# A change to a kernel

A Trainium2 kernel in raw Bass. Each change is traced through the code before it is run; then its result is given, and at the end why.

## The inputs

From the reference program:

~~~python
kernel_name = 'mk_perceiver_d1_seqx_r2_a6c956'
~~~

The reference program's inputs, by name, type and shape:

~~~text
x: float32 [8, 64, 512]
ctx_1024: float32 [8, 1601, 512]
L0_xattn_Wq: float32 [512, 512]
L0_xattn_bq: float32 [512]
L0_xattn_Wk: float32 [512, 512]
L0_xattn_bk: float32 [512]
L0_xattn_Wv: float32 [512, 512]
L0_xattn_bv: float32 [512]
L0_xattn_ln_gamma: float32 [512]
L0_xattn_ln_beta: float32 [512]
L0_attn_q_weight: float32 [512, 16, 32]
L0_attn_v_weight: float32 [512, 16, 32]
L0_attn_out_w: float32 [512, 512]
L0_attn_out_b: float32 [512]
L0_ffn_w_q: float32 [512, 512]
L0_ffn_w_k: float32 [512, 512]
L0_ffn_w_gate: float32 [512, 64]
L0_ffn_value_experts: float32 [8, 8, 512, 64]
L0_ffn_output_experts: float32 [8, 8, 64, 512]
~~~

## The kernel

This version passes the check below. Parts that the changes do not touch are left out, as marked.

~~~python
from contextlib import ExitStack
from math import sqrt
import concourse.bass as bass
from concourse import mybir
F32 = mybir.dt.float32
F32R = mybir.dt.float32r
BF16 = mybir.dt.bfloat16
ALU = mybir.AluOpType
ACT = mybir.ActivationFunctionType
AX_X = mybir.AxisListType.X
P = 128
MASKED = -1e30
LN_EPS = 1e-5
def perceiver_block(nc, a, out):
    B, S, D = a["x"].shape
    T = a["ctx_1024"].shape[1]
    N = B * S
# ... lines 18 to 24 left out
    D1 = D // H1
    H2 = 8
    D2 = D // H2
    NE = 8
    NG = S // 16
    INV1 = 1.0 / sqrt(D1)
# ... lines 31 to 33 left out
    assert (N, D, KC, NT, CH, NG) == (512, 512, 4, 4, 3, 4) and 0 < REM < P
    with ExitStack() as ctx:
        def sb(name, shape, dt=F32):
            return ctx.enter_context(nc.sbuf_tensor(name, shape, dt))
        def sem(name):
            return ctx.enter_context(nc.semaphore(name))
# ... lines 40 to 42 left out
        xres = sb("xres", [P, NT, D])
        xn = sb("xn", [P, NT, D])
        qT = sb("qT", [P, KC, N])
        g32 = sb("g32", [P, KC, D])
        mb = sb("mb", [P, KC, D])
        wk = sb("wk", [P, KC, D])
        kv = sb("kv", [P, B, D])
        sx = sb("sx", [P, B, D])
        wvh = sb("wvh", [P, KC, D], F32R)
        wvl = sb("wvl", [P, KC, D], F32R)
        gh = sb("gh", [P, KC, D], F32R)
        gl = sb("gl", [P, KC, D], F32R)
        par = sb("par", [P, 3, D])
        psum_tmp = sb("psum_tmp", [P, D])
        bq = sb("bq", [P, KC])
        ident = sb("ident", [P, P])
        identb = sb("identb", [P, P], BF16)
        headmask = sb("headmask", [P, P])
        samepos = sb("samepos", [P, 8])
        apart = sb("apart", [P, 8])
        rowrec = sb("rowrec", [P, KC, 4 * NG])
        causal = sb("causal", [P, 4 * P], BF16)
        neghalf = sb("neghalf", [P, S])
        cb = sb("cb", [P, KC, P])
        scol = sb("scol", [P, KC, 4 * B])
        halves = sb("halves", [P, 48])
        hm4 = sb("hm4", [P, 4])
        which = sb("which", [P, 32])
        batch_of = sb("batch_of", [P, B])
        ones = sb("ones", [P, 1])
        blank = sb("blank", [P, D], BF16)
        expo = sb("expo", [P, NT])
        stats = sb("stats", [P, NT, 6])
        mv = sb("mv", [P, NT, 2])
# ... lines 77 to 91 left out
        wg_raw = raw[:, 8, :].rearrange("p (k n) -> p k n", n=P)
        wg_hi = hi[:, 8, :].rearrange("p (k n) -> p k n", n=P)
        wg_lo = lo[:, 8, :].rearrange("p (k n) -> p k n", n=P)
        sxf = sx[:, :, :].rearrange("p b d -> p (b d)")
        vv = sxf[:, 0:NG * H1 * (D1 + 1)].rearrange("p (g h d) -> p g h d", g=NG, h=H1)
# ... lines 97 to 100 left out
        o_buf = [mb, qT]
        gm_rows = nc.dram_tensor("gm_rows", [H2 * NE, N], F32).ap()
        ering = sxf[:, 2112:2112 + 2 * D].rearrange("p (r n) -> p r n", r=2)
        gateT = sxf[:, 3136:3136 + N]
        gsc = raw[:, 11, :].rearrange("p (r n) -> p r n", r=2)
        gates = gsc[:, 0, :]
        gsel = gsc[:, 1, :]
        gm = sxf[:, 3648:3648 + NT * H2 * NE]
        tie = sb("tie", [P, NT * H2 * NE])
        gmax = sb("gmax", [P, NT * H2])
        ps = ctx.enter_context(nc.psum_tensor("ps", [P, 8, 512], F32))
        acc, mir = ps[:, 0:3, :], ps[:, 3:6, :]
        bank = [ps[:, n, :] for n in range(8)]
        ld_x, ld_qv, ld_wq, ld_wv, ld_wk, ld_par, ld_beta = (sem(s) for s in ("ld_x", "ld_qv", "ld_wq", "ld_wv", "ld_wk", "ld_par", "ld_beta"))
        ld_ctx = [sem(f"ld_ctx{c}") for c in range(CH + 1)]
        ld_first, ld_second = sem("ld_first"), sem("ld_second")
        first_hi, first_lo = sem("first_hi"), sem("first_lo")
        ld_bk, ld_bv, ld_wv2, ld_wg = (sem(s) for s in ("ld_bk", "ld_bv", "ld_wv2", "ld_wg"))
        ld_w = [sem("ld_w0"), sem("ld_w1")]
        consts, bfconst, blank_set = sem("consts"), sem("bfconst"), sem("blank_set")
        c_mm, c_done, ld_bq = sem("c_mm"), sem("c_done"), sem("ld_bq")
        s_stats, s_aggr, s_var, s_rstd, s_norm = (
            [sem(f"{s}{n}") for n in range(4)] for s in ("s_stats", "s_aggr", "s_var", "s_rstd", "s_norm"))
        xT_mm, xT_hi, xT_lo = sem("xT_mm"), sem("xT_hi"), sem("xT_lo")
        w_hi, w_lo, wq_low = sem("w_hi"), sem("w_lo"), sem("wq_low")
        q_mm, q_done = sem("q_mm"), sem("q_done")
        ctx_hi, ctx_lo, ctx_sum, sum_out = (sem(s) for s in ("ctx_hi", "ctx_lo", "ctx_sum", "sum_out"))
        gram_mm, cr_act, cr_dve, g_up, mir_mm, g_add, gt_mm, gh_done, gl_done = (
            sem(s) for s in ("gram_mm", "cr_act", "cr_dve", "g_up", "mir_mm", "g_add", "gt_mm", "gh_done", "gl_done"))
        m_mm, m_done, kv_mm, kv_done = (sem(s) for s in ("m_mm", "m_done", "kv_mm", "kv_done"))
        half_ones, s_mm, srow_done, sT_mm, s_done, r_mm, pick_done = (
            sem(s) for s in ("half_ones", "s_mm", "srow_done", "sT_mm", "s_done", "r_mm", "pick_done"))
        bk_near, rk_near, rv_sum, right_near, rb_done, r2_mm, r2_dve, r2_act = (
            sem(s) for s in ("bk_near", "rk_near", "rv_sum", "right_near", "rb_done", "r2_mm", "r2_dve", "r2_act"))
        att_mm, y_done, xb_done, z_done, x1_done, ob_done = (
            sem(s) for s in ("att_mm", "y_done", "xb_done", "z_done", "x1_done", "ob_done"))
        qq_done, vv_mm, vv_done, samepos_done = (sem(s) for s in ("qq_done", "vv_mm", "vv_done", "samepos_done"))
        d_mm, d_add, d_exp, sqb_mm, row_done, d_rec, nv_mm, nv_done, vv_ones = (
            sem(s) for s in ("d_mm", "d_add", "d_exp", "sqb_mm", "row_done", "d_rec", "nv_mm", "nv_done", "vv_ones"))
        lg_mm, mx_done, nm_done, e_done, eT_mm, eT_done = (
            sem(s) for s in ("lg_mm", "mx_done", "nm_done", "e_done", "eT_mm", "eT_done"))
        pT_mm, pT_hi, pT_lo, op_mm, x2_done = (sem(s) for s in ("pT_mm", "pT_hi", "pT_lo", "op_mm", "x2_done"))
        k_done, wg_hi_done, wg_lo_done, gl_mm, gT_done, gl2_mm, ge_done, g_step, gm_done = (
            sem(s) for s in ("k_done", "wg_hi_done", "wg_lo_done", "gl_mm", "gT_done", "gl2_mm", "ge_done", "g_step", "gm_done"))
        gmT_mm, gmT_done, gm_stored = (sem(s) for s in ("gmT_mm", "gmT_done", "gm_stored"))
        ld_rep = [sem("ld_rep0"), sem("ld_rep1")]
        v_zero, v_mm, v_gated, v_added = (sem(s) for s in ("v_zero", "v_mm", "v_gated", "v_added"))
        e_rec, e_scaled, num_mm, oT_done = (sem(s) for s in ("e_rec", "e_scaled", "num_mm", "oT_done"))
        o_mul, o_hi, o_lo, out_mm, fin, st_out = (sem(s) for s in ("o_mul", "o_hi", "o_lo", "out_mm", "fin", "st_out"))
        block = ctx.enter_context(nc.Block())
        W_Q1, W_OUT, W_Q2, W_K2, W_VE, W_OE = 0, 1, 2, 3, 4, 4 + NE
# ... lines 152 to 154 left out
        def half(h):
            return slice(4 * h, 4 * h + 4)
        def parts(e):
            return NT * (e + 1) if e < 2 else 2 * NT + e - 1
        def of_tile(i):
            return slice(i * P, (i + 1) * P)
        def by_batch(t):
            return t.rearrange("p k (b q) -> p k b q", q=S)
        def vq_bank():
            return bank[7][:, 2 * P:3 * P]
        def num_tile(i):
            pair_of_banks = ps[:, 2 * (i // 2):2 * (i // 2) + 2, 2 * P * (i % 2):2 * P * (i % 2) + 2 * P]
            return pair_of_banks.rearrange("p b (k q) -> p k b q", q=S)
        def chunk(c):
            return (slice(ROWS * c, ROWS * c + ROWS), P) if c < CH else (slice(CH * ROWS, CH * ROWS + 1), REM)
# ... lines 170 to 189 left out
        def head_block(t, c, j):
            return t[D1 * j:D1 * j + D1, D1 * c:D1 * c + D1]
        def by_head_of(t):
            return t.rearrange("p (c j d) -> p c j d", j=4, d=D1)
        def spread_heads(t):
            return t[:, 0:P].rearrange("p (c d) -> p c d", d=D1).unsqueeze(2).broadcast_to([P, KC, 4, D1])
        near_heads = headmask[:, :].rearrange("p (j d) -> p j d", d=D1).unsqueeze(1).broadcast_to([P, KC, 4, D1])
# ... lines 197 to 201 left out
        def by_tile(t):
            return t.rearrange("p (c j d) -> p c j d", j=4, d=D1)
        def near4(rows):
            return hm4[rows, :].unsqueeze(1).unsqueeze(3).broadcast_to([rows.stop - rows.start, KC, 4, D1])
        def pair(n):
            return slice(2 * P * n, 2 * P * n + 2 * P)
        def near_heads_of(c):
            return kv[:, 2 * c:2 * c + 2, :].rearrange("p k n -> p (k n)")
        def near_bank(j):
            return (1, 2, 4, 5)[j]
        def num_bank(c, g):
            return ((0, 3), (6, 7), (4, 5), (1, 2))[c][g // 2]
        def num_heads(c):
            pairs = ps[:, 0:4:3, :] if c == 0 else ps[:, num_bank(c, 0):num_bank(c, 0) + 2, :]
            return pairs[:, :, 0:8 * (D1 + 1)].rearrange("p k (h d) -> p k h d", d=D1 + 1)
        def turn_bank(c):
            return bank[3 * (c % 2)]
# ... lines 219 to 229 left out
        def _(sp):
# ... lines 231 to 244 left out
            sp.dma_start(mb[:, :, :], blocks(a["WqT"])).then_inc(ld_wq, 16)
# ... lines 246 to 255 left out
            sp.dma_start(beta, a["beta"].rearrange("(o d) -> o d", o=1).broadcast_to([P, D])).then_inc(ld_beta, 16)
# ... lines 257 to 262 left out
            sp.dma_start(left[0:64, :], a["bk"].rearrange("(o d) -> o d", o=1).broadcast_to([64, D])).then_inc(ld_bk, 16)
            sp.dma_start(right, a["bv"].rearrange("(o d) -> o d", o=1).broadcast_to([P, D])).then_inc(ld_bv, 16)
# ... lines 265 to 267 left out
            for t, name in ((gamma, "gamma"), (out_b, "out_b")):
                sp.dma_start(t, a[name].rearrange("(o d) -> o d", o=1).broadcast_to([P, D])).then_inc(ld_par, 16)
# ... lines 270 to 273 left out
            sp.wait_ge(wg_hi_done, 1)
            sp.dma_start(wg_raw[:, :, 0:H2 * NE], blocks(a["wg"])).then_inc(ld_wg, 16)
# ... lines 276 to 283 left out
            def load_gates(e):
                rows = gm_rows.rearrange("(k hh e) n -> hh e k n", hh=2, e=NE)
                for hh in range(2):
                    sp.dma_start(gate_rep[e % 2][hh * D2:(hh + 1) * D2, :, :],
                                 rows[hh, e].unsqueeze(0).broadcast_to([D2, KC, N])).then_inc(ld_rep[e % 2], 16)
# ... lines 289 to 309 left out
        def _(pool):
            pool.memset(ident[:, :], 0.0).then_inc(consts, 1)
            pool.memset(identb[:, :], 0.0).then_inc(consts, 1)
            pool.memset(headmask[:, :], 1.0).then_inc(consts, 1)
            pool.memset(causal[:, :], 0.0).then_inc(consts, 1)
            pool.memset(ones[:, :], 1.0).then_inc(consts, 1)
# ... lines 316 to 318 left out
            pool.memset(expo[:, :], -0.5).then_inc(consts, 1)
            pool.memset(neghalf[:, :], -0.5).then_inc(consts, 1)
            tie4 = tie[:, :].rearrange("p (g e) -> p g e", e=NE)
            for e in range(NE):
                pool.memset(tie4[:, :, e], float(NE - e)).then_inc(consts, 1)
            pool.wait_ge(consts, 7 + NE)
            for m in (ident, identb):
                pool.affine_select(out=m[:, :], in_=m[:, :], compare_op=ALU.not_equal, fill=1.0, base=0,
                                   pattern=[[-1, P]], channel_multiplier=1).then_inc(consts, 1)
            hm = headmask[:, :].rearrange("p (h d) -> p h d", d=D1)
            pool.affine_select(out=hm, in_=hm, compare_op=ALU.is_ge, fill=0.0, base=0,
                               pattern=[[-D1, 4], [0, D1]], channel_multiplier=1).then_inc(consts, 1)
            pool.wait_ge(consts, 10 + NE)
            pool.affine_select(out=hm, in_=hm, compare_op=ALU.is_ge, fill=0.0, base=D1 - 1,
                               pattern=[[D1, 4], [0, D1]], channel_multiplier=-1).then_inc(consts, 1)
# ... lines 334 to 351 left out
                        pool.wait_ge(ctx_lo, b * 4 + c + 1)
                    pool.tensor_tensor(psum_tmp[0:k, :], (raw[:, 0, :] if t == 1 else psum_tmp[0:k, :]), raw[0:k, t, :],
                                       ALU.add).then_inc(ctx_sum, 1)
                    n += 1
            def masks():
                cz = causal[:, :].rearrange("p (r j) -> p r j", j=S)
                for n, (fill, base, step) in enumerate(((MASKED, -S, -1), (0.0, -S, 0), (MASKED, 0, -1))):
                    if n:
                        pool.wait_ge(bfconst, n)
                    pool.affine_select(out=cz, in_=cz, compare_op=ALU.is_ge, fill=fill, base=base,
                                       pattern=[[0, 2 * KC], [step, S]], channel_multiplier=1).then_inc(bfconst, 1)
            for i in range(NT):
                rstd_of(0, i)
            sums(0, True)
            with pool.Fori(1, B) as b:
                sums(b, False)
            masks()
            pool.wait_ge(s_norm[0], NT)
            pool.wait_ge(ld_beta, 16)
            pool.wait_ge(sum_out, B)
            for i in range(NT):
                pool.tensor_tensor(xres[:, i, :], xres[:, i, :], beta[:, :], ALU.add).then_inc(xb_done, 1)
            for i in range(3):
                rstd_of(1, i)
                rstd_of(2, i)
            def add_out_b(i):
                if i == 0:
                    pool.wait_ge(ld_par, 32)
                pool.wait_ge(s_norm[2], i + 1)
                pool.tensor_tensor(xres[:, i, :], xres[:, i, :], out_b[:, :], ALU.add).then_inc(ob_done, 1)
            for i in range(3):
                add_out_b(i)
            rstd_of(1, 3)
            rstd_of(2, 3)
            add_out_b(3)
            pool.wait_ge(kv_mm, B)
            pool.memset(wg_raw[:, :, H2 * NE:P], 0.0).then_inc(wg_hi_done, 1)
            for i in range(NT):
                rstd_of(3, i)
            pool.wait_ge(nv_mm, KC)
# ... lines 392 to 402 left out
        def _(act):
# ... lines 404 to 445 left out
            def m_copy(b, ms=range(KC)):
                for m in ms:
                    act.wait_ge(m_mm, b * 4 + m + 1)
                    act.activation(mb[:, m, :], bank[6 + m % 2][:, :], ACT.Copy).then_inc(m_done, 1)
# ... lines 450 to 454 left out
            act.activation(wvh[:, :, :], mb[:, :, :], ACT.Copy).then_inc(w_hi, 1)
# ... lines 456 to 488 left out
            def w_high(n, slot, count):
                act.wait_ge(ld_w[slot], 16 * count)
# ... lines 491 to 510 left out
            def group_spread(n):
                act.wait_ge(r2_mm, n + 1)
                src = group_bank(n).rearrange("p (m d) -> p m d", d=D1)
                dst = kv[:, groups[n][0]:groups[n][1], :].rearrange("p b (c j d) -> p (b c) j d", j=4, d=D1)
                for j in range(4):
                    act.activation(dst[:, :, j, :], src, ACT.Copy, scale=headmask[:, D1 * j:D1 * j + 1]).then_inc(r2_act, 1)
# ... lines 517 to 541 left out
            def nearness(c):
                act.wait_ge(d_add, 2 * c + 2)
                act.activation(near_heads_of(c), near_heads_of(c), ACT.Exp, scale=2.0 * INV1).then_inc(d_exp, 1)
            def values_out(g):
                act.wait_ge(vv_mm, g + 1)
                act.activation(vv[:, g, :, 0:D1], vv_bank(g)[:, :].rearrange("p (h d) -> p h d", d=D1), ACT.Copy,
                               scale=INV1).then_inc(vv_done, 1)
            def near_high(c):
                act.wait_ge(pT_mm, c + 1)
                act.activation(natural(wvh[:, c, :]), grouped(turn_bank(c)[:, :]), ACT.Copy).then_inc(pT_hi, 1)
# ... lines 552 to 555 left out
            w_high(W_Q2, 0, 2)
# ... lines 557 to 561 left out
            act.wait_ge(wg_hi_done, 1)
            act.activation(wg_hi, wg_raw, ACT.Copy).then_inc(wg_hi_done, 1)
# ... lines 564 to 567 left out
            def exps(u):
# ... lines 569 to 571 left out
                for s in range(H2):
                    act.activation(ering[:, u % 2, s * S:(s + 1) * S], bank[u % 2][:, s * S:(s + 1) * S], ACT.Exp,
# ... lines 574 to 615 left out
        def _(pe):
            def value_query_products():
                pe.wait_ge(ld_qv, 16)
                pe.wait_ge(ld_w[0], 16)
                for c in range(KC):
                    for k in range(KC):
                        for j in range(4):
                            cols = slice(c * P + D1 * j, c * P + D1 * j + D1)
                            mm = pe.matmul(head_block(vq_bank(), c, j), raw[:, k, cols], g32[:, k, cols], start=(k == 0), stop=(k == KC - 1),
                                           skip_group_check=True)
# ... lines 626 to 635 left out
            def first_transposes(part):
                if part == 0:
                    pe.wait_ge(consts, 11 + NE)
# ... lines 639 to 660 left out
            def gram(b, first, between=None):
                second = isinstance(b, int) and b == 1
                for c in range(CH + 1):
# ... lines 664 to 666 left out
                    for t in range(r.start, r.stop):
# ... lines 668 to 714 left out
                        mm = pe.matmul(mir[:, 1, :], w, lb, start=start, stop=stop, skip_group_check=True)
                    mm.then_inc(gram_mm, 1)
            def mirror(b):
# ... lines 718 to 720 left out
                blk = lambda row, n: row[:, n * P:(n + 1) * P]
                c01 = cross[:, 2, :]
                for m, row in enumerate(((blk(c01, 0), blk(c01, 2), blk(c2, 0)),
                                         (blk(c01, 3), blk(c2, 1), blk(c3, 1)),
                                         (blk(c2, 2), blk(c3, 2), blk(c01, 1), blk(c3, 3)))):
                    for n, src in enumerate(row):
                        mm = pe.transpose(mir[:, m, n * P:(n + 1) * P], src, ident[:, :])
                mm.then_inc(mir_mm, 1)
            def g_transposes(b):
                pe.wait_ge(g_add, b * 5 + 5)
                for n, (row, col) in enumerate(((3, 0), (0, 1), (0, 2), (1, 2), (1, 3), (2, 3))):
                    mm = pe.transpose(mir[:, n // 4, (n % 4) * P:(n % 4 + 1) * P], g32[:, row, col * P:(col + 1) * P], ident[:, :])
                mm.then_inc(gt_mm, 1)
            def m_part(b, m, first):
# ... lines 735 to 744 left out
                for k in range(KC):
                    rows = slice(m * P, (m + 1) * P)
# ... lines 747 to 749 left out
            def kv_part(b, cs=range(KC)):
                if cs.start == 0:
                    pe.wait_ge(m_done, b * 4 + 4)
                for c in cs:
                    for k in range(KC):
                        for j in range(4):
                            cols = slice(c * P + D1 * j, c * P + D1 * j + D1)
                            mm = pe.matmul(head_block(bank[6], c, j), wk[:, k, cols], mb[:, k, cols],
# ... lines 758 to 760 left out
            def last_kv_part():
                b = B - 1
                for k in range(KC):
# ... lines 764 to 766 left out
                    for c in range(KC):
                        for j in range(4):
                            cols = slice(c * P + D1 * j, c * P + D1 * j + D1)
                            pe.matmul(head_block(bank[6], c, j), wk[:, k, cols], mb[:, k, cols],
                                      start=(k == 0 and c == 0), stop=False, skip_group_check=True)
                for c in range(KC):
                    for j in range(4):
                        cols = slice(c * P + D1 * j, c * P + D1 * j + D1)
                        mm = pe.matmul(head_block(bank[6], c, j), left[:, cols], right_of(b)[:, cols],
                                       start=False, stop=True, skip_group_check=True)
# ... lines 777 to 784 left out
            def run_in():
                pe.wait_ge(blank_set, 1)
# ... lines 787 to 812 left out
            def turn_sums():
                pe.wait_ge(srow_done, 1)
                for k in range(KC):
                    mm = pe.transpose(bank[7][:, k * P:(k + 1) * P], srow[:, k * P:(k + 1) * P], ident[:, :])
# ... lines 817 to 827 left out
            def group_corrections(n):
# ... lines 829 to 835 left out
                pe.matmul(group_bank(n), ident[:, :], kv[:, first:end, 0:P], start=True, stop=False, skip_group_check=True)
                pe.wait_ge(rb_done, end)
                at = group_bank(n).rearrange("p (b m) -> p b m", m=P)
                for c in range(KC):
                    for j in range(4):
                        cols = slice(c * P + D1 * j, c * P + D1 * j + D1)
                        mm = pe.matmul(at[D1 * j:D1 * j + D1, :, D1 * c:D1 * c + D1], left[:, cols], raw[:, 4 + first:4 + end, cols],
                                       start=False, stop=True, skip_group_check=True)
                mm.then_inc(r2_mm, 1)
            def attend(i):
# ... lines 846 to 857 left out
                for c in range(KC):
                    for b in (2 * i, 2 * i + 1):
                        cols = slice(c * P, (c + 1) * P)
                        p0 = S * (b % 2)
                        mm = pe.matmul(att_bank(i)[p0:p0 + S, cols], qT[:, c, b * S:(b + 1) * S], kv[:, b, cols],
# ... lines 863 to 883 left out
            def transposes_1(i):
                pe.wait_ge(s_norm[2], i + 1)
                for k in range(KC):
                    mm = pe.transpose(bank[xT_bank(1, k)][:, i * P:(i + 1) * P], xn[:, i, k * P:(k + 1) * P], ident[:, :])
                    if i % 2:
                        mm.then_inc(xT_mm, 1)
            def half_norms(c):
                pe.wait_ge(qq_done, c + 1)
                for g in range(NG):
                    col = c % 2 * NG * 4 + g
                    mm = pe.matmul(norm_bank(c)[:, col:col + 3 * NG + 1:NG], xn[:, c, g * P:(g + 1) * P],
                                   headmask[:, :].rearrange("p (h d) -> p h d", d=D1)[:, :, 0], start=True, stop=True)
                if c % 2:
                    mm.then_inc(sqb_mm, 1)
            def project_1(n, cs):
                for c in cs:
                    if n == 0:
                        pe.wait_ge(y_done, (3, 2, 0, 4)[c])
                    for k in range(KC):
                        if c == 0:
                            pe.wait_ge(xT_lo, KC + KC * n + k + 1)
                        cols = slice(c * P, (c + 1) * P)
# ... lines 906 to 926 left out
            def distances(p):
# ... lines 928 to 930 left out
                for cg in range(2):
                    for j in range(4):
                        row = slice(D1 * j, D1 * j + D1)
                        other = xn[row, 2 * p:2 * p + 2, :].rearrange("p c (g s n) -> p (c g) s n", s=2, n=S)[:, :, cg, :]
                        pe.matmul(ps[S * cg:S * cg + S, near_bank(j), :], neghalf[row, :], other, start=True, stop=False,
                                  skip_group_check=True)
                pe.wait_ge(q_done, KC + 2 * p + 2)
                for c in range(2):
                    for g in range(NG):
                        for cg in range(2):
                            tok = slice(g * P + S * cg, g * P + S * cg + S)
                            for j in range(4):
                                row = slice(D1 * j, D1 * j + D1)
                                dst = ps[S * cg:S * cg + S, near_bank(j), c * 2 * P + g * S:c * 2 * P + g * S + S]
                                mm = pe.matmul(dst, qT[row, 2 * p + c, tok], qT[row, 2 * p + c, tok], start=False, stop=True,
                                               skip_group_check=True)
                mm.then_inc(d_mm, 1)
            def head_values(g):
                if g < 2:
                    pe.wait_ge(qq_done, g + 3)
                if g == 2:
                    pe.wait_ge(row_done, 1)
                if g == 3:
                    pe.wait_ge(vv_done, 2)
                for c in range(KC):
# ... lines 956 to 984 stand in the diff
            project_1(1, range(3, KC))
            half_norms(2)
            head_values(0)
            half_norms(3)
            head_values(1)
# ... lines 990 to 1004 stand in the diff
                    pe.wait_ge(gmT_done, 1)
                else:
                    pe.wait_ge(eT_done, u - 1)
                for s in range(KC):
                    mm = pe.transpose(bank[2 + u % 2][:, s * P:(s + 1) * P], ering[:, u % 2, s * P:(s + 1) * P], ident[:, :])
                mm.then_inc(eT_mm, 1)
            def out_part(i, ks):
                for k in ks:
                    pe.wait_ge(pT_lo, k + 1)
                    rows = slice(i * P, (i + 1) * P)
                    mm = three(pe, out_bank(i)[:, :], wvh[:, k, rows], wvl[:, k, rows], hi[:, 4 + k, :], lo[:, 4 + k, :],
                               k == 0, k == KC - 1)
                if k == KC - 1:
                    mm.then_inc(op_mm, 1)
            pe.wait_ge(w_lo, 4)
            out_part(0, (0, 1))
            turn_values(2)
            turn_values(3)
# ... lines 1023 to 1030 left out
            def turn_gates():
                pe.wait_ge(gT_done, 1)
                ne = H2 * NE
                for i in range(NT):
                    mm = pe.transpose(bank[1][:, i * ne:(i + 1) * ne], gateT[0:ne, i * P:(i + 1) * P], ident[0:ne, 0:ne])
                mm.then_inc(gl2_mm, 1)
            def queries(c, h):
                if h == 0:
                    pe.wait_ge(x2_done, c + 1)
                for k in range(KC):
                    if c == 0:
                        pe.wait_ge(xT_lo, pair_base(2, h) + k + 1)
                    cols = slice(c * P, (c + 1) * P)
# ... lines 1044 to 1047 left out
            def keys(c):
                for k in range(KC):
                    cols = slice(c * P, (c + 1) * P)
# ... lines 1051 to 1060 left out
            pe.wait_ge(wg_lo_done, 1)
            for k in range(KC):
                mm = three(pe, bank[0][:, :], wg_hi[:, k, :], wg_lo[:, k, :], gh[:, k, :], gl[:, k, :], k == 0, k == KC - 1)
# ... lines 1064 to 1071 left out
            def logits_2(i):
                if i == 0:
# ... lines 1074 to 1076 left out
                    pe.wait_ge(bfconst, 3)
                if i == 2:
                    pe.wait_ge(e_done, 2 * H2)
                pe.matmul(bank[i % 2][:, :], identb[:, :], causal[:, :], start=True, stop=False, skip_group_check=True)
            def logits_of_heads(i):
                for n in range(4):
                    if i == 0 and n == KC - 1:
                        pe.wait_ge(k_done, KC)
                    for b in range(2):
                        tok = slice(i * P + b * S, i * P + b * S + S)
                        for hh in range(2):
                            j = slice(D2 * hh, D2 * hh + D2)
                            mm = pe.matmul(bank[i % 2][j, n * P + b * S:n * P + b * S + S], qT[j, n, tok], mb[j, n, tok],
                                           start=False, stop=(n == 3 and b == 1), skip_group_check=True)
                mm.then_inc(lg_mm, 1)
            def turn_gm():
                pe.wait_ge(gm_done, 1)
                ne = H2 * NE
                for i in range(NT):
                    mm = pe.transpose(bank[2][0:ne, i * P:(i + 1) * P], gm[:, i * ne:(i + 1) * ne], ident[:, :])
                mm.then_inc(gmT_mm, 1)
            def value_block(e, i):
                if e:
                    pe.wait_ge(v_gated, e * NT + i - 3)
                for k in range(KC):
                    rows = slice(i * P, (i + 1) * P)
# ... lines 1103 to 1105 left out
            def weigh(i):
# ... lines 1107 to 1109 left out
                for n in range(4):
                    for b in range(2):
                        row = slice(b * S, b * S + S)
                        col = 2 * P * (i % 2) + n * S
                        for hh in range(2):
                            mm = pe.matmul(bank[2 * (i // 2) + b][hh * D2:(hh + 1) * D2, col:col + S], vals[row, i, 2 * n + hh, :],
                                           kv[row, i, n * P + hh * S:n * P + hh * S + S], start=True, stop=True, skip_group_check=True)
# ... lines 1117 to 1134 left out
            def output_products(e):
                pe.wait_ge(w_lo, e + (7 + NE))
                bh, bl = ((wvh, wvl), (gh, gl))[e % 2]
                for i in range(NT):
# ... lines 1139 to 1147 left out
                    for k in range(KC):
                        rows = slice(i * P, (i + 1) * P)
# ... lines 1150 to 1158 left out
        def _(dve):
# ... lines 1160 to 1166 left out
            def norm_back(n, i):
                src = xn if n == 1 else xres
                dve.wait_ge(s_rstd[n], i + 1)
                dve.tensor_scalar(xn[:, i, :], src[:, i, :], mv[:, i, 0:1], rstd[:, i:i + 1],
                                  ALU.subtract, ALU.mult).then_inc(s_norm[n], 1)
            def xT_low(n, ks=range(KC)):
                for k in ks:
                    dve.wait_ge(xT_hi, KC * (n + n // 2) + k + 1)
                    dve.tensor_tensor(gl[:, k, :], bank[xT_bank(n, k)][:, :], gh[:, k, :].bitcast(F32), ALU.subtract).then_inc(xT_lo, 1)
            def query_copy(k):
                dve.wait_ge(q_mm, k + 1)
                dve.tensor_scalar(qT[:, k, :], bank[6 + k % 2][:, :], bq[:, k:k + 1], INV1, ALU.add, ALU.mult).then_inc(q_done, 1)
            def ctx_low(b, c):
                r, k = chunk(c)
                dve.wait_ge(ctx_hi, b * 4 + c + 1)
                dve.tensor_tensor(lo[0:k, r, :], raw[0:k, r, :], hi[0:k, r, :].bitcast(F32), ALU.subtract).then_inc(ctx_lo, 1)
# ... lines 1183 to 1203 left out
            def gl_lower(b):
                dve.wait_ge(gh_done, b * 3 + 1)
                dve.tensor_tensor(lower(glf), mir[:, 0:2, :].rearrange("p m n -> p (m n)")[:, 0:6 * P].rearrange("p (m n) -> p m n", m=3),
                                  lower(ghf).bitcast(F32), ALU.subtract).then_inc(gl_done, 1)
            def gl_upper(b):
                dve.wait_ge(g_add, b * 5 + 5)
                dve.wait_ge(gh_done, b * 3 + 3)
                dve.tensor_tensor(upper(glf, 5 * P), upper(g32f, 5 * P), upper(ghf, 5 * P).bitcast(F32), ALU.subtract).then_inc(gl_done, 1)
                dve.tensor_tensor(last_block(glf), last_block(g32f), last_block(ghf).bitcast(F32), ALU.subtract).then_inc(gl_done, 1)
# ... lines 1213 to 1215 left out
            def kv_spread(b):
                dve.wait_ge(kv_mm, b + 1)
                dve.tensor_tensor(by_head_of(kv[:, b, :]), spread_heads(bank[6]), near_heads, ALU.mult).then_inc(kv_done, 1)
            def sum_copy(b):
                dve.wait_ge(ctx_sum, b * NADD + NADD)
                dve.tensor_scalar(sx[:, b, :], psum_tmp[:, :], 1.0, None, ALU.mult).then_inc(sum_out, 1)
            def first_low(c, t):
# ... lines 1223 to 1227 left out
                dve.tensor_tensor(lo[:, r, :], raw[:, r, :], hi[:, r, :].bitcast(F32), ALU.subtract
                                  ).then_inc(first_lo if t < ROWS - 1 else ctx_lo, 1)
            dve.memset(blank[:, :], 0.0).then_inc(blank_set, 1)
# ... lines 1231 to 1244 left out
            def wq_part(ks, done):
                dve.tensor_tensor(wvl[:, ks, :], mb[:, ks, :], wvh[:, ks, :].bitcast(F32), ALU.subtract).then_inc(done, 1)
            dve.wait_ge(w_hi, 1)
            wq_part(slice(0, 3), wq_low)
            xT_low(0, (2, 3))
            wq_part(slice(3, 4), w_lo)
# ... lines 1251 to 1261 left out
            dve.tensor_tensor(wvl[:, :, :], wv_raw, wvh[:, :, :].bitcast(F32), ALU.subtract).then_inc(w_lo, 1)
# ... lines 1263 to 1265 left out
            dve.tensor_tensor(gl[:, :, :], g32[:, :, :], gh[:, :, :].bitcast(F32), ALU.subtract).then_inc(gl_done, 3)
            dve.tensor_reduce(samepos[:, :], ident[:, :].rearrange("p (m q) -> p q m", q=8), AX_X, ALU.add).then_inc(samepos_done, 1)
            dve.wait_ge(samepos_done, 1)
            dve.tensor_scalar(apart[:, :], samepos[:, :], 1.0, -MASKED, ALU.subtract, ALU.mult).then_inc(samepos_done, 1)
            dve.tensor_reduce(hm4[:, :], ident[:, :].rearrange("p (n j) -> p j n", j=4), AX_X, ALU.add).then_inc(pick_done, 1)
            dve.tensor_reduce(which[:, :], ident[:, :].rearrange("p (n j) -> p n j", j=4), AX_X, ALU.add).then_inc(pick_done, 1)
# ... lines 1272 to 1294 left out
            def w_low(n, slot):
                dve.wait_ge(w_hi, n + 3)
                dve.tensor_tensor(lo[:, half(slot), :], raw[:, half(slot), :], hi[:, half(slot), :].bitcast(F32),
                                  ALU.subtract).then_inc(w_lo, 1)
# ... lines 1299 to 1302 left out
            top, low = slice(0, 64), slice(64, P)
            dve.tensor_tensor(by_tile(left[top, :]), by_tile(left[top, :]), near4(top), ALU.mult).then_inc(bk_near, 1)
            dve.wait_ge(r_mm, 1)
            dve.wait_ge(ld_bv, 16)
            dve.scalar_tensor_tensor(out=right[top, :], in0=right[top, :], scalar=0.5 * T, in1=bank[0][top, :],
                                     op0=ALU.mult, op1=ALU.add).then_inc(rv_sum, 1)
            dve.tensor_tensor(by_tile(left[low, :]), by_tile(bank[0][low, :]), near4(low), ALU.mult).then_inc(rk_near, 1)
            dve.wait_ge(rv_sum, 1)
            dve.wait_ge(pick_done, 3)
            dve.tensor_tensor(by_tile(right), by_tile(right), near4(slice(0, P)), ALU.mult).then_inc(right_near, 1)
            w_low(W_Q1, 0)
            def group_spread(n):
                dve.wait_ge(r2_mm, n + 1)
                for b in range(groups[n][0], groups[n][1]):
                    m = b - groups[n][0]
                    dve.tensor_tensor(by_head_of(kv[:, b, :]), spread_heads(group_bank(n)[:, m * P:(m + 1) * P]), near_heads,
                                      ALU.mult).then_inc(r2_dve, 1)
            def last_gl_low():
                dve.wait_ge(gh_done, B * 3 - 1)
                dve.tensor_tensor(upper(glf, 5 * P), upper(g32f, 5 * P), upper(ghf, 5 * P).bitcast(F32), ALU.subtract).then_inc(gl_done, 1)
                dve.tensor_tensor(last_block(glf), last_block(g32f), last_block(ghf).bitcast(F32), ALU.subtract).then_inc(gl_done, 1)
                dve.wait_ge(gh_done, B * 3)
                dve.tensor_tensor(lower(glf), mir[:, 0:2, :].rearrange("p m n -> p (m n)")[:, 0:6 * P].rearrange("p (m n) -> p m n", m=3),
                                  lower(ghf).bitcast(F32), ALU.subtract).then_inc(gl_done, 1)
            def part1_out(i):
# ... lines 1328 to 1335 left out
                dve.scalar_tensor_tensor(out=z[:, i, :], in0=xn[:, i, :], scalar=mv[:, i, 0:1], in1=gamma[:, :],
                                         op0=ALU.subtract, op1=ALU.mult).then_inc(z_done, 1)
            def part1_residual(i):
# ... lines 1339 to 1341 left out
                dve.scalar_tensor_tensor(out=xres[:, i, :], in0=z[:, i, :], scalar=rstd[:, i:i + 1], in1=xres[:, i, :],
                                         op0=ALU.mult, op1=ALU.add).then_inc(x1_done, 1)
                dve.wait_ge(x1_done, i + 1)
                norm_front(2, i)
            def xT_pair_low(n, h, ks):
                for k in ks:
                    dve.wait_ge(xT_hi, pair_base(n, h) + k + 1)
                    dve.tensor_tensor(gl[:, k, pair(h)], bank[xT_bank(n, k)][:, pair(h)], gh[:, k, pair(h)].bitcast(F32),
                                      ALU.subtract).then_inc(xT_lo, 1)
# ... lines 1351 to 1369 left out
            dve.wait_ge(consts, 11 + NE)
            dve.tensor_tensor(by_head_of(cb[:, :, :].rearrange("p k n -> p (k n)")), spread_heads(vq_bank()), near_heads,
                              ALU.mult).then_inc(c_done, 1)
            dve.memset(vv[:, :, :, D1:D1 + 1], 1.0).then_inc(vv_ones, 1)
            w_low(W_OUT, 1)
            def row_part(m):
                dve.wait_ge(sqb_mm, m + 1)
                if m == 0:
                    dve.wait_ge(kv_mm, B)
                    dve.wait_ge(samepos_done, 2)
                dve.scalar_tensor_tensor(out=row_terms[:, 2 * m:2 * m + 2, :, :, :].rearrange("p c j g q -> p (c j g) q"),
                                         in0=norm_bank(2 * m)[:, 0:2 * NG * 4].unsqueeze(2).broadcast_to([P, 2 * NG * 4, 8]), scalar=-0.5,
                                         in1=apart[:, :].unsqueeze(1).broadcast_to([P, 2 * NG * 4, 8]),
                                         op0=ALU.mult, op1=ALU.add).then_inc(row_done, 1)
            def near_add(c):
                dve.wait_ge(d_mm, c // 2 + 1)
                dve.wait_ge(row_done, c // 2 + 1)
                for m in range(2):
                    row = row_terms[:, c, 2 * m:2 * m + 2, :, :].rearrange("p j g q -> p (j g) q").unsqueeze(2).broadcast_to([P, 2 * NG, 8, 8])
                    dve.tensor_tensor(near_heads_of(c)[:, 4 * P * m:4 * P * m + 4 * P].rearrange("p (h s q) -> p h s q", s=8, q=8),
                                      ps[:, near_bank(2 * m):near_bank(2 * m) + 2, pair(c % 2)].rearrange("p j (g s q) -> p j g s q", s=8, q=8),
# ... lines 1391 to 1401 stand in the diff
                                  ALU.subtract).then_inc(pT_lo, 1)
            row_part(0)
            near_add(0)
            near_add(1)
# ... lines 1406 to 1422 stand in the diff
                    dve.wait_ge(e_done, H2 * (u - 1))
                segments = bank[u % 2][:, :].rearrange("p (s n) -> p s n", n=S)
                dve.tensor_reduce(rz[:, u % 2, :], segments, AX_X, ALU.max).then_inc(mx_done, 1)
                dve.wait_ge(mx_done, u + 1)
                dve.tensor_scalar(negmax[:, u % 2, :], rz[:, u % 2, :], -1.0, None, ALU.mult).then_inc(nm_done, 1)
            def unit_scale(u):
                dve.wait_ge(e_done, H2 * (u + 1))
                dve.reciprocal(erec[:, u % 2, :], esum[:, u % 2, :]).then_inc(e_rec, 1)
                dve.wait_ge(e_rec, u + 1)
                e = ering[:, u % 2, :].rearrange("p (s n) -> p s n", n=S)
                dve.tensor_tensor(e, e, erec[:, u % 2, :].unsqueeze(2).broadcast_to([P, H2, S]), ALU.mult).then_inc(e_scaled, 1)
            def unit_eT(u, dst):
                dve.wait_ge(eT_mm, u + 1)
                dve.tensor_copy(dst, bank[2 + u % 2][:, :]).then_inc(eT_done, 1)
# ... lines 1437 to 1455 left out
            w_low(W_K2, 1)
            step = [0]
            def link(ins):
                step[0] += 1
                ins.then_inc(g_step, 1)
# ... lines 1461 to 1463 left out
            def gate_part(n):
                if n == 0:
                    dve.wait_ge(ge_done, 1)
                    link(dve.tensor_scalar(gates, gates, 1.0, None, ALU.add))
                    link(dve.reciprocal(gates, gates))
                if n == 1:
                    link(dve.tensor_reduce(gmax[:, :], by_head(gates), AX_X, ALU.max))
                    link(dve.tensor_tensor(by_head(gsel), by_head(gates), gmax[:, :].unsqueeze(2).broadcast_to([P, NT * H2, NE]), ALU.is_equal))
                if n == 2:
                    link(dve.tensor_tensor(gsel, gsel, tie[:, :], ALU.mult))
                    link(dve.tensor_reduce(gmax[:, :], by_head(gsel), AX_X, ALU.max))
                if n == 3:
                    link(dve.tensor_tensor(by_head(gsel), by_head(gsel), gmax[:, :].unsqueeze(2).broadcast_to([P, NT * H2, NE]), ALU.is_equal))
                    dve.tensor_tensor(gm, gsel, gates, ALU.mult).then_inc(gm_done, 1)
            w_low(W_VE, 0)
            for k in range(KC):
                dve.wait_ge(q_mm, 3 * KC + k + 1)
                dve.tensor_copy(mb[:, k, :], bank[2 + k][:, :]).then_inc(k_done, 1)
                gate_part(k)
            def gated(e, i):
# ... lines 1484 to 1487 left out
                dve.tensor_tensor(tmp[:, i % 2, :].rearrange("p (h k) -> p h k", k=D2),
                                  bank[4 + i][:, :].rearrange("p (h k) -> p h k", k=D2),
                                  g.broadcast_to([P, H2, D2]), ALU.mult).then_inc(v_gated, 1)
            def expert_lo(w):
                dve.wait_ge(w_hi, w + 7)
                dve.tensor_tensor(lo[:, half(w % 2), :], raw[:, half(w % 2), :], hi[:, half(w % 2), :].bitcast(F32),
                                  ALU.subtract).then_inc(w_lo, 1)
# ... lines 1495 to 1505 left out
            def o_times(e, i):
                if e == 0:
                    dve.wait_ge(num_mm, 2 * (i // 2) + 2)
                    dve.wait_ge(ld_rep[0], 32)
                    dve.tensor_tensor(by_batch(mb[:, :, of_tile(i)]), num_tile(i), by_batch(gate_rep[0][:, :, of_tile(i)]),
                                      ALU.mult).then_inc(o_mul, 1)
                else:
                    dve.wait_ge(oT_done, i + 1)
                    dve.wait_ge(ld_rep[1], 32)
                    dve.tensor_tensor(qT[:, :, of_tile(i)], oT[:, :, of_tile(i)], gate_rep[1][:, :, of_tile(i)], ALU.mult).then_inc(o_mul, 1)
            def o_low(e, i):
                dve.wait_ge(o_hi, NT * e + i + 1)
                dve.tensor_tensor((wvl, gl)[e][:, :, of_tile(i)], o_buf[e][:, :, of_tile(i)], (wvh, gh)[e][:, :, of_tile(i)].bitcast(F32),
                                  ALU.subtract).then_inc(o_lo, 1)
# ... lines 1520 to 1543 left out
            for e in range(2, NE):
                dve.wait_ge(ld_rep[e % 2], 32 * (e // 2 + 1))
                dve.wait_ge(o_hi, parts(e - 2))
                dve.tensor_tensor(o_buf[e % 2][:, :, :], oT[:, :, :], gate_rep[e % 2][:, :, :], ALU.mult).then_inc(o_mul, 1)
                expert_lo(NE + e)
                dve.wait_ge(o_hi, parts(e))
                dve.tensor_tensor((wvl, gl)[e % 2][:, :, :], o_buf[e % 2][:, :, :], (wvh, gh)[e % 2][:, :, :].bitcast(F32),
                                  ALU.subtract).then_inc(o_lo, 1)
# ... lines 1552 to 1554 left out
def kernel(x, ctx_1024, L0_xattn_Wq, L0_xattn_bq, L0_xattn_Wk, L0_xattn_bk, L0_xattn_Wv, L0_xattn_bv,
# ... lines 1556 to 1560 left out
    D = x.shape[-1]
# ... lines 1562 to 1583 left out
~~~

## The check

Each version is built for the chip and then run in the instruction-level simulator with its race detector on. The run must end, and the outputs must be finite and agree with the reference within bounds. A version can fail by a data race, a semaphore race, a deadlock, NaN or inf, wrong values, a read of memory that it has not written, or a refusal by the build. The simulator fills memory that was never written with NaN and refuses most reads of bytes that still belong to an earlier tile. The race detector takes semaphore waits and drains, with what follows from them, as order. Queue order serves between TensorE's matmuls and transposes, except in the row-tile case below; on another engine it does not order a compute instruction's write after an earlier compute instruction's read, whatever the distance. It also counts as data races, when nothing orders them, two engines on one PSUM bank and 32-partition quadrant, reads included; two matmuls from different row tiles of one tiling mode into one bank and quadrant; and two Pool instructions in which different Q7 cores both read or both write the same 16 partitions, the cores being counted from each operand's start partition. A wait on an engine's compute instruction covers its earlier compute instructions. Most reads of SBUF or PSUM bytes last written under another tensor's name are refused, padding included.

## Change 1, to the kernel above

~~~diff
--- before.py
+++ after.py
@@ -956,29 +956,38 @@
                     pe.wait_ge(q_done, KC + c + 1)
                     mm = pe.matmul(vv_bank(g)[:, c * P:(c + 1) * P], qT[:, c, g * P:(g + 1) * P], cb[:, c, :], start=True, stop=True)
                 mm.then_inc(vv_mm, 1)
-            def near_values(c, gs=range(NG)):
-                pe.wait_ge(d_exp, c + 1)
-                if c == 0:
+            def near_values(n, gs):
+                pe.wait_ge(d_exp, 2 * n + 2)
+                if n == 0:
                     pe.wait_ge(vv_ones, 1)
                     pe.wait_ge(row_done, 2)
-                if c == 2:
+                else:
                     pe.wait_ge(d_add, 8)
                 for g in gs:
-                    pe.wait_ge(vv_done, g + 1 if c != 1 or g < 2 else NG)
+                    pe.wait_ge(vv_done, g + 1 if g < 2 else NG)
                     for j in range(4):
-                        for cg in range(2):
-                            row = slice(S * cg, S * cg + S)
-                            col = (g % 2) * 4 + j
-                            mm = pe.matmul(bank[num_bank(c, g)][row, col * (D1 + 1):(col + 1) * (D1 + 1)],
-                                           near_heads_of(c)[row, j * 2 * P + g * S:j * 2 * P + g * S + S],
-                                           vv[row, g, 4 * c + j, :], start=True, stop=True, skip_group_check=True)
+                        for turned in range(2):
+                            c = 2 * n + turned
+                            for cg in range(2):
+                                row = slice(S * cg, S * cg + S)
+                                out_row = S * (1 - cg if turned else cg)
+                                col = (g % 2) * 4 + j
+                                mm = pe.matmul(bank[num_bank(c, g)][out_row:out_row + S, col * (D1 + 1):(col + 1) * (D1 + 1)],
+                                               near_heads_of(c)[row, j * 2 * P + g * S:j * 2 * P + g * S + S],
+                                               vv[row, g, 4 * c + j, :], start=True, stop=True, skip_group_check=True)
                 if gs.stop == NG:
-                    mm.then_inc(nv_mm, 1)
+                    mm.then_inc(nv_mm, 2)
             def turn_values(c):
                 pe.wait_ge(nv_done, c + 1)
                 for g in range(NG):
                     tok = slice(g * P, (g + 1) * P)
-                    mm = pe.transpose(turn_bank(c)[:, tok], mb[:, c, tok], ident[:, :])
+                    if c % 2 == 0:
+                        mm = pe.transpose(turn_bank(c)[:, tok], mb[:, c, tok], ident[:, :])
+                    else:
+                        for side in range(2):
+                            row = slice(S * side, S * side + S)
+                            back = g * P + S * (1 - side)
+                            mm = pe.transpose(turn_bank(c)[:, back:back + S], mb[row, c, tok], ident[row, row])
                 mm.then_inc(pT_mm, 1)
             distances(0)
             pe.wait_ge(c_done, 1)
@@ -990,15 +999,12 @@
             distances(1)
             head_values(2)
             near_values(0, range(0, 2))
+            head_values(3)
+            near_values(0, range(2, NG))
             near_values(1, range(0, 2))
-            head_values(3)
-            near_values(2, range(0, 2))
-            near_values(0, range(2, NG))
+            turn_values(0)
             near_values(1, range(2, NG))
-            near_values(2, range(2, NG))
-            turn_values(0)
             turn_values(1)
-            near_values(3)
             def transpose_e(u):
                 pe.wait_ge(e_scaled, u + 1)
                 if u < 2:
@@ -1391,11 +1397,17 @@
                                       row, ALU.add).then_inc(d_add, 1)
             def near_norm(c):
                 dve.wait_ge(nv_mm, c + 1)
-                dve.reciprocal(rowrec[:, c, :].rearrange("p (k h) -> p k h", k=2), num_heads(c)[:, :, :, D1]).then_inc(d_rec, 1)
-                dve.wait_ge(d_rec, c + 1)
-                per_head = rowrec[:, c, :].rearrange("p (k h) -> p k h", k=2).unsqueeze(3).broadcast_to([P, 2, 8, D1])
-                dve.tensor_tensor(mb[:, c, :].rearrange("p (k h d) -> p k h d", k=2, d=D1), num_heads(c)[:, :, :, 0:D1], per_head,
-                                  ALU.mult).then_inc(nv_done, 1)
+                parts_of = range(2) if c == 0 else range(1)
+                count = 2 // len(parts_of)
+                steps = 2 if c == 0 else c + 2
+                for n in parts_of:
+                    heads = ps[:, num_bank(c, 2 * n):num_bank(c, 2 * n) + count, 0:8 * (D1 + 1)].rearrange("p k (h d) -> p k h d", d=D1 + 1)
+                    per_head = rowrec[:, c, :].rearrange("p (k h) -> p k h", k=2)[:, n:n + count, :]
+                    dve.reciprocal(per_head, heads[:, :, :, D1]).then_inc(d_rec, 1)
+                    dve.wait_ge(d_rec, n + 1 if c == 0 else steps)
+                    ins = dve.tensor_tensor(mb[:, c, :].rearrange("p (k h d) -> p k h d", k=2, d=D1)[:, n:n + count, :, :], heads[:, :, :, 0:D1],
+                                            per_head.unsqueeze(3).broadcast_to([P, count, 8, D1]), ALU.mult)
+                ins.then_inc(nv_done, 1)
             def near_low(c):
                 dve.wait_ge(pT_hi, c + 1)
                 dve.tensor_tensor(natural(wvl[:, c, :]), grouped(turn_bank(c)[:, :]), natural(wvh[:, c, :].bitcast(F32)),
@@ -1406,17 +1418,17 @@
             row_part(1)
             near_add(2)
             near_add(3)
-            w_low(W_Q2, 0)
             near_norm(0)
             near_norm(1)
+            near_low(0)
             near_norm(2)
-            near_low(0)
             near_low(1)
-            dve.wait_ge(wg_hi_done, 2)
-            dve.tensor_tensor(wg_lo, wg_raw, wg_hi.bitcast(F32), ALU.subtract).then_inc(wg_lo_done, 1)
             near_norm(3)
             near_low(2)
             near_low(3)
+            w_low(W_Q2, 0)
+            dve.wait_ge(wg_hi_done, 2)
+            dve.tensor_tensor(wg_lo, wg_raw, wg_hi.bitcast(F32), ALU.subtract).then_inc(wg_lo_done, 1)
             def unit_max(u):
                 dve.wait_ge(lg_mm, u + 1)
                 if u >= 2:
~~~

### Trace

1. Hunks, in order.
- `near_values(n, gs)`: now covers c = 2n, 2n+1; odd c writes PSUM partitions `S * (1 - cg)`; waits `d_exp` 2n+2, `d_add` 8 for n=1, new `vv_done` rule; `nv_mm` rises by 2.
- `turn_values`: odd c uses two 64-row transposes per g into `turn_bank(c)`, operands `mb[row, c, tok]`, `ident[row, row]`.
- PE order: calls to `near_values`, `head_values(3)`, `turn_values(0)`, `turn_values(1)` rearranged.
- `near_norm`: c=0 split per bank; `d_rec` counts change.
- DVE order: `near_low`/`near_norm` interleaved; `w_low(W_Q2, 0)` and the `wg_lo` block moved to the end.

2. Constants. NG = 4 = S // 16, and `bank[1][:, s*S:(s+1)*S]` with H2 = 8 segments in 512 columns gives S = 64. `head_block` with four heads per 128 columns gives D1 = 32. `num_bank`: c0 (0,3), c1 (6,7), c2 (4,5), c3 (1,2). `turn_bank(c)`: bank 0 for even c, bank 3 for odd c.

3. Do the interleaved matmuls of `near_values` collide across row tiles? For n=0, g=0, j=0, in issue order:
- c0, cg0: rows 0-63, bank 0, partitions 0-63.
- c0, cg1: rows 64-127, bank 0, partitions 64-127.
- c1, cg0: rows 0-63, bank 6, partitions 64-127.
- c1, cg1: rows 64-127, bank 6, partitions 0-63.
Within one c, each bank half is always written from one row tile; different c use different banks. Stationary is 64×64, moving is `vv[row, g, 4*c+j, :]` with 33 columns, both starting at partition `S*cg`; output starts at 0 or 64. Columns end at 8·33 = 264 ≤ 512. Each matmul has `start=True, stop=True`, so cleared bits lose no partial sum. No collision inside this loop.

4. Earlier writers of those banks from other row tiles. Banks 1, 2, 4, 5 were written by `distances` with 32-row tiles; n=1 waits `d_add` 8, which follows `dve.wait_ge(d_mm, 2)`, so those writes and the DVE reads have ended. Banks 6/7 for c=1: `vv_bank` and `norm_bank` are left out. For g<2 the wait is `vv_done` g+1 after `head_values(2)`, as c=1 had before; for g≥2 it is NG, now for every c, at least as strong as before; `row_done` 2 precedes both. These waits close what is printed.

5. `nv_mm` counts. n=0 ends at 2, n=1 at 4. `near_norm(c)` waits 1, 2, 3, 4: waits 1 and 2 are met by the first increment alone, 3 and 4 by the second. Pool's `wait_ge(nv_mm, KC)` = 4 is met by the last matmul. The kernel already holds `then_inc(gl_done, 3)` on a compute instruction, and whether 2 on TensorE is refused the Trainium skill does not say in so many words. No wait is ambiguous.

6. `near_norm` and `d_rec`. c=0: `parts_of = range(2)`, count 1; n=0 reads `ps[:, 0:1]`, d_rec 1, wait 1; n=1 reads `ps[:, num_bank(0,2)=3 : 4]`, d_rec 2, wait 2. c=1: count 2, banks 6:8, d_rec 3, steps 3. c=2: banks 4:6, 4. c=3: banks 1:3, 5. All match. The two halves write disjoint `rowrec` and `mb` ranges; `nv_done` on the last covers the earlier one. Shapes `[P, count, 8, 32]` agree.

7. Deadlock? PE: `near_values(0, ...)` needs `d_exp` 2, `row_done` 2, available after `near_add(1)`, `row_part(1)`, with `half_norms(3)` issued earlier. `near_values(1, range(0,2))` needs `d_exp` 4 and `d_add` 8, which depend on `distances(1)`, already issued. `turn_values(0)` needs `nv_done` 1 from `nv_mm` 2. DVE: `near_low(0)` needs `pT_hi` 1, `near_norm(2)` needs `nv_mm` 4, `near_low(1)` needs `turn_values(1)`. Then PE waits `w_lo` 4 before `turn_values(2)`, while DVE's `near_low(2)` now precedes `w_low(W_Q2, 0)`. Which increment is the fourth? `w_low(n)` waits `w_hi` n+3, so two splits precede: `wq_part(slice(3,4), w_lo)` 1, `wvl ... wv_raw` 2, `w_low(W_Q1)` 3, `w_low(W_OUT)` 4. W_Q2 is the fifth, so the wait is met earlier. The ACT order of `near_high` against `w_high(W_Q2, 0, 2)` is left out; ACT's printed `wg_hi` line waits on Pool only. No printed cycle.

8. Banks under `turn_values`. `turn_values(0)` writes bank 0 after `nv_done` 1, which covers DVE's reads of banks 0 and 3 and, through `nv_mm`, the c0 matmuls. `turn_values(1)` writes bank 3 after `nv_done` 2. `turn_values(2)` rewrites bank 0: `nv_done` 3 comes from `near_norm(2)`, queued on DVE after `near_low(0)`, and `out_part(0, (0, 1))` waited `pT_lo` 1 and 2 as well. `turn_values(3)` on bank 3 is likewise behind `pT_lo` 2. The cross-engine side is ordered.

9. Values of the odd transposes. For odd c, `mb` partitions 64-127 hold cg0 tokens and 0-63 hold cg1. side 0 (rows 0-63) goes to `back = g*P + 64`, side 1 to `g*P`. Input [64, 128] gives output [128, 64]; `ident[row, row]` is a 64×64 identity at the same start partition. The swap is undone correctly.

10. Do the two sides collide? For c=1:
- g=0, side 0: operands on partitions 0-63, writes `bank[3][0:128, 64:128]`.
- g=0, side 1: operands on partitions 64-127, writes `bank[3][0:128, 0:64]`.
- g=2: columns 320:384, then 256:320. g=3: 448:512, then 384:448.
The Trainium skill, page "TensorE: Matmul & The Clock Gate", states that the row tile follows the start partition of the operands and that a transpose is a matmul. So side 0 is row tile 0 and side 1 is row tile 64, both of the 64-row by 128-column mode. Both outputs span all four quadrants of bank 3. Between them stands no wait or drain: the only wait is `pe.wait_ge(nv_done, c + 1)` ahead of the loop, and `then_inc(pT_mm, 1)` sits on the last transpose. The Trainium skill, page "PSUM — Partial Sum Buffer", states that writes from different row tiles into one bank and quadrant collide and must be synchronised by software; disjoint columns of one bank do not separate them. The check excludes queue order across row tiles of one tiling mode in one bank and quadrant. This is a PSUM bank conflict, first at c=1, g=0, side 1, again at c=3.

11. Moved DVE blocks. `w_low(W_Q2, 0)` keeps its own `w_hi` wait, and the `wg_lo` line keeps `wg_hi_done` 2; PE waits `wg_lo_done` 1 before reading `wg_lo`. The consumer wait for W_Q2's low part is left out. Moving writes later behind their own waits adds no printed hazard.

12. Weighing. Counts, shapes and values close; no printed deadlock. The unordered pair in step 10 occurs on every schedule, at `turn_values(1)`, and nothing earlier is shown to fail; a build refusal of the 64-row transposes is not supported by the printed lines. The forecast is a data race on bank 3.

Verdict before the run: it fails with a data race (chance of passing: 8 in 100).

### Result

The version failed with a data race.

~~~text
PsumBankConflict: PSUM bank conflict (core 0): PE WRITE(ps) and the earlier PE WRITE(ps) both use PSUM bank 3, partitions 0-31, and nothing orders them: the earlier instruction is PE instruction #2741 and engine PE is only synchronized with PE instructions through #2672. PSUM collision: two Tensor Engine matmuls from different row tiles (stationary operands at SBUF partitions 0 and 64, tiling mode 64x128) write the same PSUM bank quadrant (partitions 0-127 and 0-127) without ordering. The PE array runs different row tiles of one tiling mode concurrently; on trn2 this is NRT error 1004 (PSUM_COLLISION) at 4 or more fp32 columns per matmul and silently wrong sums at 1-2 columns.
Prior Instruction I-2842 :  PE Matmult wait:S[nv_done]>=2 out=[dt.float32@ps_set+1600:[[4096, 128], [1, 64]]] in=[dt.float32@ident_set:[[128, 64], [1, 64]], dt.float32@mb_set+512:[[2048, 64], [1, 128]]] start_tensor_calc=True stop_tensor_calc=True is_transpose=True tile_size=(64, 128) tile_position=(0, 0) 
Current Instruction I-2843 :  PE Matmult out=[dt.float32@ps_set+1536:[[4096, 128], [1, 64]]] in=[dt.float32@ident_set+8256:[[128, 64], [1, 64]], dt.float32@mb_set+131584:[[2048, 64], [1, 128]]] start_tensor_calc=True stop_tensor_calc=True is_transpose=True tile_size=(64, 128) tile_position=(64, 0) 
~~~

## Trying a fix

Step 10 found this fault. I-2842 and I-2843 are sides 0 and 1 of `turn_values(1)`, g=0: `tile_position` (0, 0) and (64, 0), columns 64:128 and 0:64 of bank 3. Both need one full-height row tile; selecting `ident` columns supplies it.

~~~diff
--- before.py
+++ after.py
@@ -988,5 +988,6 @@
                             row = slice(S * side, S * side + S)
                             back = g * P + S * (1 - side)
-                            mm = pe.transpose(turn_bank(c)[:, back:back + S], mb[row, c, tok], ident[row, row])
+                            mm = pe.matmul(turn_bank(c)[:, back:back + S], mb[:, c, tok], ident[:, row], start=True, stop=True,
+                                           skip_group_check=True)
                 mm.then_inc(pT_mm, 1)
             distances(0)
~~~

Each product contracts all 128 partitions, so both sides use one row tile and queue order serves. `ident[:, row]` selects the same tokens for the same swapped columns; neither product accumulates. Plain fp32 products replace transposes, so rounding is a small risk, and the selecting zeros require finite `mb`, which the full-range normalisation writes. The moved `w_low` and earlier bank 6 writes rest partly on left-out lines, and a later fault may have been hidden. Chance of passing: 81 in 100.

The patched version passed the check.

The run confirms that the patch closes the race and keeps the results in bounds, though the patched version was not run on a chip. It cures the fault: one row tile serves both sides. It gives up transpose mode and half-height operands for odd c; the swapped output rows stay. "Both need one full-height row tile" is too strong: a semaphore wait between the sides would also order them.

## Why change 1 failed

The rule is in the Trainium skill, page "PSUM — Partial Sum Buffer": two TensorE writes from different row tiles of one tiling mode must not meet in one bank and quadrant, and software has to order them. Before the change each transpose in `turn_values` took all 128 rows, so queue order was enough. A chip would be harmed: with 64 columns per write, that page gives error 1004.

The trace in hindsight. The forecast was right, and step 10 decided it. Step 4 rested on the left-out `vv_bank` and `norm_bank`; step 7 on the left-out ACT order and a `w_lo` count from printed increments only; step 11 on a left-out consumer wait. The patched version keeps all those lines and `then_inc(nv_mm, 2)`, and its pass settles these doubts and step 5's for the check only. The build accepted the 64-row transposes. The repeat at c=3 was never reached, since the run stopped at c=1. The patched version keeps step 9's mapping of sides to columns, and its values agree with the reference within bounds; the 64-row transposes themselves were not checked for values.

To carry over. When a change splits a 128-row matmul or transpose into halves whose operands start at different partitions, list bank and output partitions for each half: halves from different row tiles that share a bank and quadrant need a wait or an explicit drain between them, or separate banks, even with disjoint columns. Otherwise keep the operands at full height, so that one row tile serves both.
